# Rebalancing chunk 0's high-half rounding, chunk 4's first layer norm and the order of the final chunks across the scalar, vector and GpSimd queues

A Trainium2 kernel in raw Bass, reviewed for correctness before it was run.

## The reference

~~~python
import numpy as np
import jax
import jax.numpy as jnp
def _softmax(x, axis=-1):
    return jax.nn.softmax(x, axis=axis)
def _gelu(x):
    return jax.nn.gelu(x, approximate=True)
def _silu(x):
    return jax.nn.silu(x)
def _sigmoid(x):
    return jax.nn.sigmoid(x)
def _layernorm(x, axis=-1, eps=1e-05):
    m = jnp.mean(x, axis=axis, keepdims=True)
    v = jnp.var(x, axis=axis, keepdims=True)
    return (x - m) / jnp.sqrt(v + eps)
def _scatter_add(tgt, idx, src, axis=0):
    return tgt.at[idx].add(src)
def _segment_sum(src, seg, n):
    return jax.ops.segment_sum(src, seg, n)
kernel_name = 'mk_seq_preln_d1_jaxref_r4_8f208d'
def setup_inputs(seed: int=0):
    np.random.seed(seed)
    _w = jnp.asarray
    def _L0_attn_setup():
        import jax, jax.numpy as jnp
        import numpy as np
        DIM = 256
        B, T = (4, 1024)
        CAP = 10.0
        EPS_N = 1e-06
        EPS_RMS = 1e-08
        def softcap(x, a=CAP):
            return a * jnp.tanh(x / a)
        key = jax.random.key(seed)
        k1, k2 = jax.random.split(key)
        x = jax.random.normal(k1, (B, T, DIM), dtype=jnp.float32)
        W = jax.random.normal(k2, (DIM, 4 * DIM), dtype=jnp.float32) / np.sqrt(DIM)
        b = jnp.zeros((4 * DIM,), dtype=jnp.float32)
        input_bias = -jnp.ones((DIM,), dtype=jnp.float32)
        scale = jnp.ones((DIM,), dtype=jnp.float32)
        return {'x': x, 'W': W, 'b': b, 'input_bias': input_bias, 'scale': scale}
    _L0_attn_in = _L0_attn_setup()
    def _L0_ffn_setup():
        import jax, jax.numpy as jnp
        import numpy as np
        B, S, H, F, G = (8, 512, 256, 1024, 128)
        EPS = 1e-05
        def _dequant(q, scales, g):
            K, N = q.shape
            w = (q.astype(jnp.float32) - 128.0).reshape(K // g, g, N) * scales[:, None, :]
            return w.reshape(K, N)
        key = jax.random.key(seed)
        ks = jax.random.split(key, 8)
        x = jax.random.normal(ks[0], (B, S, H), dtype=jnp.float32)
        ln_gamma = jnp.ones((H,), jnp.float32)
        ln_beta = jnp.zeros((H,), jnp.float32)
        fc1_q = jax.random.randint(ks[1], (H, F), 0, 64, dtype=jnp.int32)
        fc2_q = jax.random.randint(ks[2], (F, H), 0, 64, dtype=jnp.int32)
        fc1_scales = jax.random.uniform(ks[3], (H // G, F), jnp.float32) * 0.02 + 0.001
        fc2_scales = jax.random.uniform(ks[4], (F // G, H), jnp.float32) * 0.02 + 0.001
        fc1_bias = jax.random.normal(ks[5], (F,), jnp.float32) * 0.02
        fc2_bias = jax.random.normal(ks[6], (H,), jnp.float32) * 0.02
        return {'x': x, 'ln_gamma': ln_gamma, 'ln_beta': ln_beta, 'fc1_q': fc1_q, 'fc1_scales': fc1_scales, 'fc1_bias': fc1_bias, 'fc2_q': fc2_q, 'fc2_scales': fc2_scales, 'fc2_bias': fc2_bias}
    _L0_ffn_in = _L0_ffn_setup()
    _d = {'L0_attn_x': _L0_attn_in['x'], 'L0_attn_W': _L0_attn_in['W'], 'L0_attn_b': _L0_attn_in['b'], 'L0_attn_input_bias': _L0_attn_in['input_bias'], 'L0_attn_scale': _L0_attn_in['scale'], 'L0_ffn_ln_gamma': _L0_ffn_in['ln_gamma'], 'L0_ffn_ln_beta': _L0_ffn_in['ln_beta'], 'L0_ffn_fc1_q': _L0_ffn_in['fc1_q'], 'L0_ffn_fc1_scales': _L0_ffn_in['fc1_scales'], 'L0_ffn_fc1_bias': _L0_ffn_in['fc1_bias'], 'L0_ffn_fc2_q': _L0_ffn_in['fc2_q'], 'L0_ffn_fc2_scales': _L0_ffn_in['fc2_scales'], 'L0_ffn_fc2_bias': _L0_ffn_in['fc2_bias']}
    _x0 = _d['L0_attn_x']
    _d['L0_attn_x'] = jax.random.normal(jax.random.fold_in(jax.random.key(seed), 1), (2, 2048, 256), dtype=_x0.dtype)
    del _x0
    return _d
def reference(L0_attn_x, L0_attn_W, L0_attn_b, L0_attn_input_bias, L0_attn_scale, L0_ffn_ln_gamma, L0_ffn_ln_beta, L0_ffn_fc1_q, L0_ffn_fc1_scales, L0_ffn_fc1_bias, L0_ffn_fc2_q, L0_ffn_fc2_scales, L0_ffn_fc2_bias):
    def _L0_attn_ref(x, W, b, input_bias, scale):
        import jax, jax.numpy as jnp
        import numpy as np
        DIM = 256
        B, T = (4, 1024)
        CAP = 10.0
        EPS_N = 1e-06
        EPS_RMS = 1e-08
        def softcap(x, a=CAP):
            return a * jnp.tanh(x / a)
        pre = jnp.einsum('btd,df->btf', x, W) + b
        i_pre, f_pre, o_pre, z = jnp.split(pre, 4, axis=-1)
        i_gate = softcap(i_pre + input_bias)
        f_gate = -jax.nn.softplus(f_pre)
        o_sig = jax.nn.sigmoid(o_pre)
        tz = jnp.tanh(z)
        seq = (jnp.swapaxes(i_gate, 0, 1), jnp.swapaxes(f_gate, 0, 1), jnp.swapaxes(o_sig, 0, 1), jnp.swapaxes(tz, 0, 1))
        c0 = jnp.zeros((x.shape[0], DIM), dtype=x.dtype)
        n0 = jnp.zeros_like(c0)
        m0 = jnp.zeros_like(c0)
        def step(carry, inp):
            c, n, m = carry
            i_t, f_t, o_t, tz_t = inp
            m_next = jnp.maximum(f_t + m, i_t)
            i_s = jnp.exp(i_t - m_next)
            f_s = jnp.exp(f_t + m - m_next)
            c = f_s * c + i_s * tz_t
            n = f_s * n + i_s
            h = o_t * (c / (n + EPS_N))
            return ((c, n, m_next), h)
        _, hs = jax.lax.scan(step, (c0, n0, m0), seq)
        out = jnp.swapaxes(hs, 0, 1)
        rms = jnp.sqrt(jnp.mean(jnp.square(out), axis=-1, keepdims=True) + EPS_RMS)
        out = out / rms * scale
        return out
    def _L0_ffn_ref(x, ln_gamma, ln_beta, fc1_q, fc1_scales, fc1_bias, fc2_q, fc2_scales, fc2_bias):
        import jax, jax.numpy as jnp
        import numpy as np
        B, S, H, F, G = (8, 512, 256, 1024, 128)
        EPS = 1e-05
        def _dequant(q, scales, g):
            K, N = q.shape
            w = (q.astype(jnp.float32) - 128.0).reshape(K // g, g, N) * scales[:, None, :]
            return w.reshape(K, N)
        residual = x
        mu = jnp.mean(x, axis=-1, keepdims=True)
        var = jnp.mean(jnp.square(x - mu), axis=-1, keepdims=True)
        h = (x - mu) * jax.lax.rsqrt(var + EPS) * ln_gamma + ln_beta
        hf = h.reshape(-1, H)
        w1 = _dequant(fc1_q, fc1_scales, G)
        y = hf @ w1 + fc1_bias
        y = jax.nn.silu(y)
        w2 = _dequant(fc2_q, fc2_scales, G)
        z = y @ w2 + fc2_bias
        return residual + 0.5 * z.reshape(residual.shape)
    x = L0_attn_x
    x = x + _L0_attn_ref(_layernorm(x, axis=-1), L0_attn_W, L0_attn_b, L0_attn_input_bias, L0_attn_scale)
    x = x + _L0_ffn_ref(_layernorm(x, axis=-1), L0_ffn_ln_gamma, L0_ffn_ln_beta, L0_ffn_fc1_q, L0_ffn_fc1_scales, L0_ffn_fc1_bias, L0_ffn_fc2_q, L0_ffn_fc2_scales, L0_ffn_fc2_bias)
    return x
_drawn_inputs = setup_inputs
def setup_inputs(seed=0):
    import zlib
    import numpy as np
    out = dict(_drawn_inputs(seed))
    spreads = {'L0_attn_b': (0.0, 0.1),
     'L0_attn_input_bias': (-1.0, 0.2),
     'L0_attn_scale': (1.0, 0.2),
     'L0_ffn_ln_gamma': (1.0, 0.2),
     'L0_ffn_ln_beta': (0.0, 0.1)}
    factors = {}
    for name, (base, spread) in spreads.items():
        noise = np.random.default_rng([zlib.crc32(name.encode()), seed]).standard_normal(out[name].shape)
        drawn = base * np.exp(spread * noise) if base else spread * noise
        out[name] = jnp.asarray(drawn.astype(out[name].dtype))
    for name, factor in factors.items():
        out[name] = (out[name] * factor).astype(out[name].dtype)
    return out
~~~

## The kernel before

This version passed the check below.

Parts that the change does not touch are left out, as marked.

~~~python
from contextlib import ExitStack
import concourse.bass as bass
from concourse import mybir
F32 = mybir.dt.float32
F32R = mybir.dt.float32r
I32 = mybir.dt.int32
ALU = mybir.AluOpType
ACT = mybir.ActivationFunctionType
P = 128
SEQS, STEPS, D = 2, 2048, 256
GATES, F = 4 * D, 1024
T = 512
TT = T // P
CHUNKS = SEQS * STEPS // T
KD = D // P
KF = F // P
GJ = GATES // P
CAP = 10.0
EPS_N, EPS_RMS, EPS_LN = 1e-6, 1e-8, 1e-5
ZERO_POINT = 128.0
GATE_ORDER = [0, 1, 2, 3, 6, 7, 4, 5]
I_TILES, F_TILES, Z_TILES, O_TILES = (0, 1), (2, 3), (4, 5), (6, 7)
COL_B, COL_IB, COL_GAMMA, COL_BETA, COL_B1 = 0, GJ, GJ + KD, GJ + 2 * KD, GJ + 3 * KD
COLS = COL_B1 + KF
XBUFS = 5
YBUFS = 4
# ... lines 27 to 30 left out
def layer(nc, x, w_gates, cols, scale_row, fc1_q, fc1_scales, fc2_q, fc2_scales, b2_row, out):
    x_view = x.rearrange("s (c t p) d -> s c p t d", t=TT, p=P)
    out_view = out.rearrange("s (c t p) d -> s c p t d", t=TT, p=P)
    with ExitStack() as ctx:
        def sb(name, shape, dt=F32):
            return ctx.enter_context(nc.sbuf_tensor(name, shape, dt))
        def ps(name, shape):
            return ctx.enter_context(nc.psum_tensor(name, shape, F32))
        def sem(name):
            return ctx.enter_context(nc.semaphore(name))
# ... lines 41 to 54 left out
        col = sb("col", [P, COLS])
        gate_bias = sb("gate_bias", [P, GJ])
        b1_all = sb("b1_all", [P, KF])
        scale_bc = sb("scale_bc", [P, D])
# ... lines 59 to 65 left out
        gt_lo = sb("gt_lo", [P, KD, T], F32R)
        y = sb("y", [P, YBUFS, T])
        y_hi = sb("y_hi", [P, KF, T], F32R)
        y_lo = sb("y_lo", [P, KF, T], F32R)
        rec = [sb(f"rec{s}", [P, 3, KD, T]) for s in range(2)]
# ... lines 71 to 107 left out
        def xt(c):
            return [y_hi[:, 0:KD], y_lo[:, 0:KD]] if c == 1 else [xt_hi[:], xt_lo[:]]
        ident_ready, half_ready = sem("ident_ready"), sem("half_ready")
        wg_in = [sem(f"wg_in{k}") for k in range(KD)]
# ... lines 112 to 133 left out
        gt_ready, gt_hi_done, gt_lo_done = sem("gt_ready"), sem("gt_hi_done"), sem("gt_lo_done")
        fc1_done, silu_done = sem("fc1_done"), sem("silu_done")
        y_hi_done, y_lo_done = sem("y_hi_done"), sem("y_lo_done")
        fc2_done, final_done = sem("fc2_done"), sem("final_done")
        block = ctx.enter_context(nc.Block())
# ... lines 139 to 173 left out
        def _(pe):
            def three_passes(dst, w_pair, w_at, a_pair, a_at, start, stop):
# ... lines 176 to 178 left out
                return pe.matmul(dst, wl[w_at], ah[a_at], start=False, stop=stop)
            def gates(c, tiles):
                x_hi, x_lo = xt(c)
                for j in tiles:
# ... lines 183 to 188 left out
                    elif c == 3 and j < 2:
                        pe.wait_ge(silu_done, at(0, 8, j + 3))
                    elif c >= 3:
                        pe.wait_ge(silu_done, at(c - 3, 8, j + 5))
                    elif c == 2 and j < 2:
                        pe.wait_ge(gate_done, at(1, 8, j + 3))
# ... lines 195 to 214 left out
            def fc1(c, tiles):
                for j in tiles:
                    if c == 0 and j in (4, 5):
                        pe.wait_ge(b1_ready, 1)
                    elif c == 0 and j >= 6:
                        pe.wait_ge(silu_done, at(0, 8, j - 5))
                    elif j >= 4:
                        pe.wait_ge(silu_done, at(c, 8, j - 3))
                    elif exists(c + 2):
                        pe.wait_ge(gate_done, at(c + 2, 8, j + 5))
                    else:
                        pe.wait_ge(silu_done, at(c - 1, 8, j + 5))
                    dst = fc1_bank(c, j)
                    f = slice(j * P, j * P + P)
# ... lines 229 to 244 left out
            def fc2(c, tiles):
                for n in tiles:
                    u = n // 2
                    if n % 2 == 0:
                        if c >= 1:
                            pe.wait_ge(final_done, at(c - 1, 2, u + 1))
                        elif n == 0:
                            pe.wait_ge(silu_done, at(0, 8, 6))
                            pe.wait_ge(w2_ready, 1)
                    for k in range(KF):
                        if n == 0:
                            pe.wait_ge(y_lo_done, at(c, 8, k + 1))
                        ins = three_passes(fc2_out(c, n), (y_hi, y_lo), (slice(None), k, slice(n * P, n * P + P)),
                                           (w2_hi, w2_lo), (slice(None), k), k == 0, k == KF - 1)
                    if n % 2 or (c == CHUNKS - 1 and n == 2):
                        ins.then_inc(fc2_done, 1)
            def fc2_both(c, half):
                for k in range(KF):
                    for u in range(2):
# ... lines 264 to 267 left out
                        n = 2 * u + half
                        ins = three_passes(z_ps[:, u, half], (y_hi, y_lo), (slice(None), k, slice(n * P, n * P + P)),
                                           (w2_hi, w2_lo), (slice(None), k), k == 0, k == KF - 1)
                        if half and k == KF - 1:
# ... lines 272 to 311 left out
            for n in range(TT):
                pe.wait_ge(xn_done, n + 1)
                for k in range(KD):
                    ins = pe.transpose(t_ps[:, k, n * P:(n + 1) * P], xn[:, n, k * P:(k + 1) * P], ident[:])
                    if n == TT - 1:
                        ins.then_inc(xt_ready, 1)
            gates(0, range(0, 5))
            x_turned(1)
            gates(0, range(5, GJ))
            gates(1, range(0, 7))
            x_turned(2)
            gates(1, range(7, GJ))
            gates(2, range(0, 2))
            h_turned(0)
            gates(2, range(2, GJ))
            shifted_bias()
            g_turned(0)
            fc1(0, range(0, 6))
            x_turned(3)
            fc1(0, range(6, KF))
            gates(3, range(0, 2))
            h_turned(1)
            gates(3, range(2, GJ))
            fc2(0, range(0, 3))
            g_turned(1)
# ... lines 337 to 342 left out
            for t in range(4, CHUNKS - 1):
                gates(t, range(GJ))
                fc2(t - 3, range(0, 2))
                g_turned(t - 2)
# ... lines 347 to 350 left out
                fc1(t - 2, range(2, KF))
            gates(7, range(GJ))
            fc2(4, range(0, 2))
            g_turned(5)
# ... lines 355 to 369 left out
        def _(act):
            def gates(c, tiles):
                s = c % 2
                for j in tiles:
# ... lines 374 to 425 left out
            def silu_alone(c, tiles):
                for j in tiles:
                    act.wait_ge(fc1_done, at(c, 8, j + 1))
                    if c >= 1 or j >= YBUFS:
                        act.wait_ge(y_lo_done, at(c, 8, j + 1 - YBUFS))
                    act.activation(y[:, j % YBUFS], fc1_bank(c, j), ACT.Silu, bias=b1_all[:, j:j + 1]
                                   ).then_inc(silu_done, 1)
            def silu(c, tiles):
                for j in tiles:
                    act.wait_ge(fc1_done, at(c, 8, j + 1))
                    if c >= 1 or j >= YBUFS:
                        act.wait_ge(y_lo_done, at(c, 8, j + 1 - YBUFS))
                    act.activation(y[:, j % YBUFS], fc1_bank(c, j), ACT.Silu, bias=b1_all[:, j:j + 1]
                                   ).then_inc(silu_done, 1)
                    act.wait_ge(silu_done, at(c, 8, j + 1))
                    act.activation(y_hi[:, j], y[:, j % YBUFS], ACT.Copy).then_inc(y_hi_done, 1)
            act.dma_start(rows[:, 0, 2:TT], x_view[0, 0, :, 2:TT]).then_inc(x_landed[0], 16)
            act.dma_start(wg_raw[:, 1], w_gates[P:2 * P, :]).then_inc(wg_in[1], 16)
            act.preload_act_table_set("sigmoid_and_others")
            for k in range(KD):
                act.wait_ge(wg_in[k], 16)
                act.activation(wg_hi[:, k], wg_raw[:, k], ACT.Copy).then_inc(wg_split_hi, 1)
            x_high(0)
            act.wait_ge(bias_ready, 3)
            gates(0, I_TILES)
            act.preload_act_table_set("natural_log_exp_and_others")
            exp_i(0)
            act.preload_act_table_set("sigmoid_and_others")
            gates(0, F_TILES)
            x_high(1)
            gates(0, range(4, 7))
            act.wait_ge(w1_scaled, 1)
            act.activation(w1_hi[:, 1], w1_f[:, 1], ACT.Copy).then_inc(w1_rounded, 1)
            gates(0, range(7, GJ))
            x_normalised(2)
            gates(1, I_TILES)
            act.preload_act_table_set("natural_log_exp_and_others")
            reciprocal(0)
            exp_i(1)
            act.preload_act_table_set("sigmoid_and_others")
            gates(1, F_TILES)
            x_high(2)
            gates(1, range(4, GJ))
            gates(2, I_TILES)
            square_sums(0)
            gates(2, range(2, GJ))
            g_normalised(0)
            g_high(0)
            act.preload_act_table_set("natural_log_exp_and_others")
            reciprocal(1)
            exp_i(2)
            x_normalised(3)
            act.preload_act_table_set("silu_and_others")
            act.wait_ge(b1_ready, 1)
            silu(0, range(0, 2))
            x_high(3)
            silu(0, range(2, 4))
            silu_alone(0, range(4, KF))
            gates(3, range(0, 1))
            square_sums(1)
            gates(3, range(1, 2))
            act.preload_act_table_set("sigmoid_and_others")
            gates(3, range(2, GJ))
            act.preload_act_table_set("natural_log_exp_and_others")
            exp_i(3)
            g_normalised(1)
            x_normalised(4)
            g_high(1)
            reciprocal(2)
            act.preload_act_table_set("silu_and_others")
            silu(1, range(0, 2))
            x_high(4)
            silu(1, range(2, 5))
            square_sums(2)
            silu(1, range(5, KF))
            act.preload_act_table_set("sigmoid_and_others")
            for t in range(4, CHUNKS - 1):
                if t == 4:
                    gates(t, range(GJ))
                    act.preload_act_table_set("natural_log_exp_and_others")
                    x_normalised(t + 1)
                    g_high(t - 2)
                    reciprocal(t - 1)
                    exp_i(t)
                else:
                    gates(t, range(0, 7))
                    x_normalised(t + 1)
                    gates(t, range(7, GJ))
                    act.preload_act_table_set("natural_log_exp_and_others")
                    reciprocal(t - 1)
                    exp_i(t)
                    g_high(t - 2)
                act.preload_act_table_set("silu_and_others")
                x_high(t + 1)
                silu(t - 2, range(0, 2))
                square_sums(t - 1)
                silu(t - 2, range(2, KF))
                act.preload_act_table_set("sigmoid_and_others")
            gates(7, range(GJ))
            act.preload_act_table_set("natural_log_exp_and_others")
            reciprocal(6)
            exp_i(7)
            g_high(5)
            act.preload_act_table_set("silu_and_others")
            square_sums(6)
            silu(5, range(KF))
            g_normalised(6)
            act.preload_act_table_set("natural_log_exp_and_others")
            reciprocal(7)
            g_high(6)
            act.preload_act_table_set("silu_and_others")
            silu(6, range(0, 2))
            square_sums(7)
            silu(6, range(2, KF))
            g_high(7)
            silu(7, range(KF))
        @block.vector
        def _(dve):
            def ln1_sums(c):
                b = c % XBUFS
                if c == 0:
                    dve.wait_ge(x_half_landed, 16)
                else:
                    dve.wait_ge(x_landed[b], at(c // XBUFS, 16, 16))
                for n in range(TT):
                    if c == 0 and n == 2:
                        dve.wait_ge(x_landed[0], 16)
                    dve.bn_stats(bn1[:, n], rows[:, b, n]).then_inc(ln1_stat, 1)
            def ln1_means(c):
                s = c % 2
                dve.wait_ge(ln1_stat, at(c, 10, TT))
                for n in range(TT):
                    dve.bn_aggr(mv1[:, n], bn1[:, n]).then_inc(ln1_stat, 1)
                dve.wait_ge(ln1_stat, at(c, 10, 2 * TT))
                if c >= 2:
                    dve.wait_ge(ln1_r, at(c - 2, 2, 2))
                dve.tensor_scalar(ve1[:, s], mv1[:, :, 1], EPS_LN, None, ALU.add).then_inc(ln1_stat, 1)
                dve.tensor_scalar(nm1[:, s], mv1[:, :, 0], -1.0, None, ALU.mult).then_inc(ln1_stat, 1)
            def ln1(c):
                ln1_sums(c)
                ln1_means(c)
            def x_normalised(c):
                dve.wait_ge(ln1_r, at(c, 2, 2))
                if c >= 1:
                    dve.wait_ge(xt_ready, at(c - 1, 2, 2))
                for n in range(TT):
                    dve.tensor_scalar(xn[:, n], rows[:, c % XBUFS, n], r1[:, c % 2, n:n + 1], nr1[:, c % 2, n:n + 1],
                                      ALU.mult, ALU.add).then_inc(xn_done, 1)
# ... lines 574 to 585 left out
            def maximum(c, blocks):
# ... lines 587 to 594 left out
                for k in blocks:
                    dve.tensor_tensor_scan(rec[s][:, 0, k], f_gate[:, s, k], rec[s][:, 1, k], carry[:, s, 0, k:k + 1],
                                           ALU.mult, ALU.max).then_inc(max_done, 1)
            def denominators(c, blocks):
                s = c % 2
                dve.wait_ge(iz_ready, at(c, 1, 1))
# ... lines 601 to 611 left out
            def numerators(c, blocks=range(KD)):
# ... lines 613 to 619 left out
                dve.tensor_copy(carry[:, s, 2], rec[s][:, 2, :, T - 1]).then_inc(carried, 1)
            def input_times_z(c):
                r = rec[c % 2]
                dve.wait_ge(i_ready, at(c, 1, 1))
# ... lines 624 to 634 left out
            def refined(c):
                v = rec[c % 2][:, 1]
                dve.wait_ge(newton_done, at(c, 2, 1))
                dve.scalar_tensor_tensor(out=v, in0=rec[c % 2][:, 0], scalar=2.0, in1=v, op0=ALU.subtract,
                                         op1=ALU.mult, reverse0=True).then_inc(newton_done, 1)
            def h(c):
                dve.wait_ge(newton_done, at(c, 2, 2))
                dve.wait_ge(oc_ready, at(c, 1, 1))
                dve.tensor_tensor(rec[c % 2][:, 0], rec[c % 2][:, 1], rec[c % 2][:, 2], ALU.mult).then_inc(h_done, 1)
            def mean_square(c):
                dve.wait_ge(sq_done, at(c, 4, 4))
                dve.tensor_scalar(meansq[:, c % 2], sumsq[:, c % 2], 1.0 / D, EPS_RMS, ALU.mult, ALU.add
                                  ).then_inc(ms_ready, 1)
            def h_scaled(c):
                dve.wait_ge(rrms_ready, at(c, 1, 1))
                for n in range(TT):
                    dve.scalar_tensor_tensor(out=g[:, n], in0=t_ps[:, n // 2, n % 2 * D:n % 2 * D + D],
                                             scalar=rrms[:, c % 2, n:n + 1], in1=scale_bc[:],
                                             op0=ALU.mult, op1=ALU.mult).then_inc(hs_done, 1)
            def residual(c):
                b = c % XBUFS
                dve.wait_ge(hs_done, at(c, 4, 4))
                dve.wait_ge(xn_done, at(c, 4, 4))
                dve.tensor_tensor(rows[:, b], rows[:, b], g[:], ALU.add).then_inc(x1_done, 1)
            def ln2_sums(c):
                dve.wait_ge(x1_done, at(c, 1, 1))
                for n in range(TT):
                    dve.bn_stats(bn2[:, n], rows[:, c % XBUFS, n]).then_inc(ln2_stat, 1)
            def ln2(c):
                s = c % 2
                dve.wait_ge(ln2_stat, at(c, 11, TT))
                for n in range(TT):
                    dve.bn_aggr(mv2[:, n], bn2[:, n]).then_inc(ln2_stat, 1)
                dve.wait_ge(ln2_stat, at(c, 11, 2 * TT))
                if c >= 2:
                    dve.wait_ge(base_r, at(c - 2, 3, 3))
                dve.tensor_scalar(ve2[:, s, 1], mv2[:, :, 1], 1.0 + EPS_LN, EPS_LN * EPS_LN, ALU.mult, ALU.add
                                  ).then_inc(ln2_stat, 1)
                dve.tensor_scalar(nm2[:, s], mv2[:, :, 0], -1.0, None, ALU.mult).then_inc(ln2_stat, 1)
                dve.tensor_scalar(ve2[:, s, 0], mv2[:, :, 1], EPS_LN, None, ALU.add).then_inc(ln2_stat, 1)
            def y_low(c, tiles):
                for j in tiles:
                    dve.wait_ge(y_hi_done, at(c, 8, j + 1))
                    dve.tensor_tensor(y_lo[:, j], y[:, j % YBUFS], y_hi[:, j].bitcast(F32), ALU.subtract
                                      ).then_inc(y_lo_done, 1)
            def base_bias(c):
                b = c % XBUFS
                dve.wait_ge(b2_halved, 1)
                dve.wait_ge(base_done, at(c, 5, 4))
                dve.tensor_tensor(rows[:, b], rows[:, b], b2_bc[:].unsqueeze(1).to_broadcast([P, TT, D]), ALU.add
                                  ).then_inc(base_done, 1)
            def last_final(n):
                b = (CHUNKS - 1) % XBUFS
                dve.wait_ge(fc2_done, at(CHUNKS - 1, 2, n))
                dve.wait_ge(base_done, at(CHUNKS - 1, 5, 5))
                dve.scalar_tensor_tensor(out=rows[:, b, n], in0=fc2_out(CHUNKS - 1, n), scalar=0.5, in1=rows[:, b, n],
                                         op0=ALU.mult, op1=ALU.add).then_inc(final_done, 1)
            def final(c, u):
                b = c % XBUFS
                dve.wait_ge(fc2_done, at(c, 2, u + 1))
                dve.wait_ge(base_done, at(c, 5, 5))
                dve.scalar_tensor_tensor(out=rows[:, b, 2 * u:2 * u + 2], in0=z_ps[:, u], scalar=0.5,
                                         in1=rows[:, b, 2 * u:2 * u + 2], op0=ALU.mult, op1=ALU.add
                                         ).then_inc(final_done, 1)
            dve.memset(minus_half[:], -0.5).then_inc(half_ready, 1)
            dve.memset(carry[:, :, 0], 1.0).then_inc(carry_zeroed, 1)
            dve.memset(carry[:, :, 1:3], 0.0).then_inc(carry_zeroed, 1)
            ln1(0)
            x_normalised(0)
            for k in range(KD):
                dve.wait_ge(wg_split_hi, k + 1)
                dve.tensor_tensor(wg_lo[:, k], wg_raw[:, k], wg_hi[:, k].bitcast(F32), ALU.subtract
                                  ).then_inc(wg_split_lo, 1)
            x_low(0)
            dve.wait_ge(col_in, 16)
            dve.scalar_tensor_tensor(out=gate_bias[:, 0:2], in0=col[:, 0:2], scalar=1.0,
                                     in1=col[:, COL_IB:COL_IB + KD], op0=ALU.mult, op1=ALU.add).then_inc(bias_ready, 1)
            dve.tensor_scalar(gate_bias[:, 2:4], col[:, 2:4], -1.0, None, ALU.mult)
            dve.tensor_copy(gate_bias[:, 4:6], col[:, 6:8])
            dve.tensor_copy(gate_bias[:, 6:8], col[:, 4:6]).then_inc(bias_ready, 1)
            dve.wait_ge(bias_ready, 2)
            dve.tensor_scalar(gate_bias[:, 0:2], gate_bias[:, 0:2], 1.0 / CAP, None, ALU.mult).then_inc(bias_ready, 1)
            ln1(1)
            ln1(2)
            x_normalised(1)
            dve.wait_ge(q1_in, 16)
            dve.wait_ge(s1_in, 16)
            dve.scalar_tensor_tensor(out=w1_f, in0=q1[:], scalar=-ZERO_POINT, in1=s1[:],
                                     op0=ALU.add, op1=ALU.mult).then_inc(w1_scaled, 1)
            dve.wait_ge(w1_scaled, 1)
            dve.tensor_copy(w1_hi[:, 0], w1_f[:, 0]).then_inc(w1_rounded, 1)
            maximum(0, range(KD))
            x_low(1)
            denominators(0, range(KD))
            divisor(0)
            numerators(0)
            newton(0)
            refined(0)
            o_times_c(0)
            x_low(2)
            h(0)
            dve.wait_ge(w1_rounded, KD)
            dve.tensor_tensor(w1_lo[:], w1_f, w1_hi[:].bitcast(F32), ALU.subtract).then_inc(w1_ready, 1)
            maximum(1, range(0, 1))
            mean_square(0)
            ln1_sums(3)
            dve.wait_ge(row_in, 16)
            h_scaled(0)
            residual(0)
            ln2_sums(0)
            ln2(0)
            ln1_means(3)
            maximum(1, range(1, KD))
            denominators(1, range(KD))
            dve.wait_ge(beta_w1, 1)
            dve.tensor_tensor(b1_all[:], z_ps[:, 0, 0, 0:KF], col[:, COL_B1:COL_B1 + KF], ALU.add
                              ).then_inc(b1_ready, 1)
            divisor(1)
            g_low(0)
            numerators(1)
            o_times_c(1)
            newton(1)
            refined(1)
            h(1)
            input_times_z(2)
            y_low(0, range(0, 2))
            x_low(3)
            dve.wait_ge(q2_in, 16)
            dve.wait_ge(s2_in, 16)
            dve.scalar_tensor_tensor(out=w2_f, in0=q2[:], scalar=-ZERO_POINT, in1=s2,
                                     op0=ALU.add, op1=ALU.mult).then_inc(w2_scaled, 1)
            y_low(0, range(2, KF))
            ln1(4)
            mean_square(1)
            dve.wait_ge(w2_rounded, 1)
            dve.tensor_tensor(w2_lo[:], w2_f, w2_hi[:].bitcast(F32), ALU.subtract).then_inc(w2_ready, 1)
            h_scaled(1)
            residual(1)
            ln2_sums(1)
            ln2(1)
            maximum(2, range(KD))
            denominators(2, range(KD))
            divisor(2)
            numerators(2, range(0, 1))
            g_low(1)
            numerators(2, range(1, KD))
            newton(2)
            o_times_c(2)
            refined(2)
            y_low(1, range(0, 1))
            h(2)
            y_low(1, range(1, 2))
            x_low(4)
            base_bias(0)
            y_low(1, range(2, 3))
            mean_square(2)
            y_low(1, range(3, 4))
            final(0, 0)
            h_scaled(2)
            y_low(1, range(4, 5))
            residual(2)
            y_low(1, range(5, 6))
            final(0, 1)
            ln2_sums(2)
            y_low(1, range(6, 7))
            ln2(2)
            y_low(1, range(7, KF))
            maximum(3, range(KD))
            for t in range(4, CHUNKS - 1):
                if t == 4:
                    ln1(t + 1)
                    denominators(t - 1, range(KD))
                    divisor(t - 1)
                    numerators(t - 1)
                    o_times_c(t - 1)
                    g_low(t - 2)
                    newton(t - 1)
                    refined(t - 1)
                    h(t - 1)
                    x_low(t + 1)
                    base_bias(t - 3)
                    final(t - 3, 0)
                    y_low(t - 2, range(0, 1))
                    input_times_z(t)
                    y_low(t - 2, range(1, 2))
                else:
                    y_low(t - 3, range(6, KF))
                    ln1(t + 1)
                    if t == 5:
                        maximum(t - 1, range(KD))
                    denominators(t - 1, range(KD))
                    divisor(t - 1)
                    numerators(t - 1)
                    o_times_c(t - 1)
                    base_bias(t - 3)
                    newton(t - 1)
                    refined(t - 1)
                    g_low(t - 2)
                    h(t - 1)
                    final(t - 3, 0)
                    input_times_z(t)
                    x_low(t + 1)
                    maximum(t, range(KD))
                    y_low(t - 2, range(0, 2))
                mean_square(t - 1)
                final(t - 3, 1)
                y_low(t - 2, range(2, 3))
                h_scaled(t - 1)
                y_low(t - 2, range(3, 4))
                residual(t - 1)
                y_low(t - 2, range(4, 5))
                ln2_sums(t - 1)
                y_low(t - 2, range(5, 6))
                ln2(t - 1)
            y_low(4, range(6, KF))
            denominators(6, range(KD))
            divisor(6)
            numerators(6)
            o_times_c(6)
            base_bias(4)
            newton(6)
            refined(6)
            h(6)
            g_low(5)
            input_times_z(7)
            maximum(7, range(KD))
            final(4, 0)
            denominators(7, range(KD))
            divisor(7)
            final(4, 1)
            mean_square(6)
            y_low(5, range(0, 1))
            h_scaled(6)
            y_low(5, range(1, 2))
            residual(6)
            y_low(5, range(2, 3))
            ln2_sums(6)
            y_low(5, range(3, 4))
            ln2(6)
            y_low(5, range(4, KF))
            numerators(7)
            base_bias(5)
            o_times_c(7)
            newton(7)
            g_low(6)
            refined(7)
            h(7)
            final(5, 0)
            final(5, 1)
            y_low(6, range(0, 1))
            base_bias(6)
            y_low(6, range(1, 2))
            mean_square(7)
            y_low(6, range(2, 3))
            h_scaled(7)
            y_low(6, range(3, 4))
            residual(7)
            y_low(6, range(4, 5))
            ln2_sums(7)
            ln2(7)
            y_low(6, range(5, KF))
            g_low(7)
            final(6, 0)
            final(6, 1)
            base_bias(7)
            y_low(7, range(KF))
            final(7, 0)
            last_final(2)
            last_final(3)
        @block.gpsimd
        def _(pool):
            def ln1_root(c):
                s = c % 2
                pool.wait_ge(ln1_stat, at(c, 10, 10))
                if c >= 2:
                    pool.wait_ge(xn_done, at(c - 2, 4, 4))
                pool.tensor_tensor(r1[:, s], ve1[:, s], minus_half[:], ALU.pow).then_inc(ln1_r, 1)
                pool.wait_ge(ln1_r, at(c, 2, 1))
                pool.tensor_tensor(nr1[:, s], nm1[:, s], r1[:, s], ALU.mult).then_inc(ln1_r, 1)
            def input_times_z(c):
                r = rec[c % 2]
                pool.wait_ge(i_ready, at(c, 1, 1))
                pool.wait_ge(gate_done, at(c, 8, 6))
                pool.tensor_tensor(r[:, 2], r[:, 2], r[:, 1], ALU.mult).then_inc(iz_ready, 1)
            def y_high(c, j):
                pool.wait_ge(silu_done, at(c, 8, j + 1))
                pool.tensor_copy(y_hi[:, j], y[:, j % YBUFS]).then_inc(y_hi_done, 1)
            def rms_root(c):
                pool.wait_ge(ms_ready, at(c, 1, 1))
                pool.tensor_tensor(rrms[:, c % 2], meansq[:, c % 2], minus_half[:], ALU.pow).then_inc(rrms_ready, 1)
            def ln2_root(c):
                s = c % 2
                pool.wait_ge(ln2_stat, at(c, 11, 11))
                if c >= 1:
                    pool.wait_ge(g_done, at(c - 1, 4, 4))
                pool.tensor_tensor(r2[:, 1], ve2[:, s, 1], minus_half[:], ALU.pow).then_inc(ln2_r, 1)
                pool.wait_ge(ln2_r, at(c, 2, 1))
                pool.tensor_tensor(nr2[:, 1], nm2[:, s], r2[:, 1], ALU.mult).then_inc(ln2_r, 1)
            def g_normalised(c):
                pool.wait_ge(ln2_r, at(c, 2, 2))
                for n in range(TT):
                    pool.tensor_scalar(g[:, n], rows[:, c % XBUFS, n], r2[:, 1, n:n + 1], nr2[:, 1, n:n + 1],
                                       ALU.mult, ALU.add).then_inc(g_done, 1)
            def base(c):
                s, b = c % 2, c % XBUFS
                pool.wait_ge(ln2_stat, at(c, 11, 11))
                if c >= 1:
                    pool.wait_ge(base_done, at(c - 1, 5, 4))
                pool.tensor_tensor(r2[:, 0], ve2[:, s, 0], minus_half[:], ALU.pow).then_inc(base_r, 1)
                pool.wait_ge(base_r, at(c, 3, 1))
                pool.tensor_tensor(nr2[:, 0], nm2[:, s], r2[:, 0], ALU.mult).then_inc(base_r, 1)
                pool.tensor_scalar(up2[:], r2[:, 0], 1.0, None, ALU.add).then_inc(base_r, 1)
                pool.wait_ge(base_r, at(c, 3, 3))
                pool.wait_ge(g_done, at(c, 4, 4))
                for n in range(TT):
                    pool.tensor_scalar(rows[:, b, n], rows[:, b, n], up2[:, n:n + 1], nr2[:, 0, n:n + 1],
                                       ALU.mult, ALU.add).then_inc(base_done, 1)
            pool.memset(ident[:], 0.0).then_inc(ident_ready, 1)
            pool.wait_ge(ident_ready, 1)
            pool.affine_select(out=ident[:], in_=ident[:], compare_op=ALU.not_equal, fill=1.0, base=0,
                               pattern=[[-1, P]], channel_multiplier=1).then_inc(ident_ready, 1)
            pool.wait_ge(half_ready, 1)
            ln1_root(0)
            ln1_root(1)
            ln1_root(2)
            input_times_z(0)
            pool.wait_ge(b2_in, 16)
            pool.tensor_scalar(b2_bc[:], b2_bc[:], 0.5, 0.0, ALU.mult, ALU.add).then_inc(b2_halved, 1)
            rms_root(0)
            pool.wait_ge(x1_done, at(0, 1, 1))
            input_times_z(1)
            ln2_root(0)
            ln1_root(3)
            for j in range(4, KF):
                y_high(0, j)
            pool.wait_ge(w2_scaled, 1)
            pool.tensor_copy(w2_hi[:], w2_f).then_inc(w2_rounded, 1)
            ln1_root(4)
            rms_root(1)
            ln2_root(1)
            base(0)
            pool.wait_ge(h_done, at(2, 1, 1))
            input_times_z(3)
            rms_root(2)
            ln2_root(2)
            g_normalised(2)
            for t in range(4, CHUNKS - 1):
                ln1_root(t + 1)
                base(t - 3)
                rms_root(t - 1)
                ln2_root(t - 1)
                g_normalised(t - 1)
            base(4)
            base(5)
            rms_root(6)
            ln2_root(6)
            base(6)
            rms_root(7)
            ln2_root(7)
            g_normalised(7)
            base(7)
def kernel(L0_attn_x, L0_attn_W, L0_attn_b, L0_attn_input_bias, L0_attn_scale, L0_ffn_ln_gamma, L0_ffn_ln_beta,
           L0_ffn_fc1_q, L0_ffn_fc1_scales, L0_ffn_fc1_bias, L0_ffn_fc2_q, L0_ffn_fc2_scales, L0_ffn_fc2_bias):
    import numpy as np
    import concourse.bacc as bacc
    from concourse.bass_utils import run_bass_kernel_spmd
    def by_partition(v):
        return np.asarray(v).reshape(-1, P).T
    arrays = {
        "x": np.asarray(L0_attn_x),
        "w_gates": np.asarray(L0_attn_W),
        "cols": np.ascontiguousarray(np.concatenate([by_partition(v) for v in (
            L0_attn_b, L0_attn_input_bias, L0_ffn_ln_gamma, L0_ffn_ln_beta, L0_ffn_fc1_bias)], axis=1)),
        "scale_row": np.asarray(L0_attn_scale),
        "fc1_q": np.asarray(L0_ffn_fc1_q),
        "fc1_scales": np.asarray(L0_ffn_fc1_scales),
        "fc2_q": np.asarray(L0_ffn_fc2_q),
        "fc2_scales": np.asarray(L0_ffn_fc2_scales),
        "b2_row": np.asarray(L0_ffn_fc2_bias),
    }
    nc = bacc.Bacc("TRN2", target_bir_lowering=False, num_devices=1)
    args = [nc.dram_tensor(n, a.shape, mybir.dt.from_np(a.dtype), kind="ExternalInput").ap() for n, a in arrays.items()]
    out = nc.dram_tensor("out", (SEQS, STEPS, D), F32, kind="ExternalOutput").ap()
    layer(nc, *args, out)
    r = run_bass_kernel_spmd(nc, [arrays], core_ids=[0])
    return r.results[0]["out"]
~~~

## The change

The change takes stalls out of a hand-scheduled, software-pipelined kernel. The rounding of the last four SiLU tiles of chunk 0 moves from GpSimd to the vector engine, next to the subtraction that uses it, so GpSimd can round the second FFN weight sooner. Chunk 4's layer-norm statistics are split so that chunk 1's root-mean-square path goes first on both engines. In the tail, chunk 6's reciprocal and chunk 7's exponential start before chunk 7's output-gate tiles, and the vector queue is reordered to feed the recurrence and the normalisation earlier.

~~~diff
--- before.py
+++ after.py
@@ -520,12 +520,14 @@
                 silu(t - 2, range(0, 2))
                 square_sums(t - 1)
                 silu(t - 2, range(2, KF))
                 act.preload_act_table_set("sigmoid_and_others")
-            gates(7, range(GJ))
+            gates(7, range(0, 6))
             act.preload_act_table_set("natural_log_exp_and_others")
             reciprocal(6)
             exp_i(7)
+            act.preload_act_table_set("sigmoid_and_others")
+            gates(7, range(6, GJ))
             g_high(5)
             act.preload_act_table_set("silu_and_others")
             square_sums(6)
             silu(5, range(KF))
@@ -676,8 +678,11 @@
                 for j in tiles:
                     dve.wait_ge(y_hi_done, at(c, 8, j + 1))
                     dve.tensor_tensor(y_lo[:, j], y[:, j % YBUFS], y_hi[:, j].bitcast(F32), ALU.subtract
                                       ).then_inc(y_lo_done, 1)
+            def y_high(c, j):
+                dve.wait_ge(silu_done, at(c, 8, j + 1))
+                dve.tensor_copy(y_hi[:, j], y[:, j % YBUFS]).then_inc(y_hi_done, 1)
             def base_bias(c):
                 b = c % XBUFS
                 dve.wait_ge(b2_halved, 1)
                 dve.wait_ge(base_done, at(c, 5, 4))
@@ -762,17 +767,21 @@
             dve.wait_ge(q2_in, 16)
             dve.wait_ge(s2_in, 16)
             dve.scalar_tensor_tensor(out=w2_f, in0=q2[:], scalar=-ZERO_POINT, in1=s2,
                                      op0=ALU.add, op1=ALU.mult).then_inc(w2_scaled, 1)
-            y_low(0, range(2, KF))
-            ln1(4)
+            y_low(0, range(2, 4))
+            for j in range(4, KF):
+                y_high(0, j)
+                y_low(0, range(j, j + 1))
             mean_square(1)
+            ln1_sums(4)
             dve.wait_ge(w2_rounded, 1)
             dve.tensor_tensor(w2_lo[:], w2_f, w2_hi[:].bitcast(F32), ALU.subtract).then_inc(w2_ready, 1)
             h_scaled(1)
             residual(1)
             ln2_sums(1)
             ln2(1)
+            ln1_means(4)
             maximum(2, range(KD))
             denominators(2, range(KD))
             divisor(2)
             numerators(2, range(0, 1))
@@ -850,29 +859,29 @@
             denominators(6, range(KD))
             divisor(6)
             numerators(6)
             o_times_c(6)
-            base_bias(4)
             newton(6)
             refined(6)
             h(6)
+            input_times_z(7)
+            base_bias(4)
             g_low(5)
-            input_times_z(7)
             maximum(7, range(KD))
+            denominators(7, range(KD))
             final(4, 0)
-            denominators(7, range(KD))
+            mean_square(6)
             divisor(7)
-            final(4, 1)
-            mean_square(6)
             y_low(5, range(0, 1))
             h_scaled(6)
             y_low(5, range(1, 2))
+            final(4, 1)
             residual(6)
-            y_low(5, range(2, 3))
+            y_low(5, range(2, 4))
             ln2_sums(6)
-            y_low(5, range(3, 4))
+            y_low(5, range(4, 5))
             ln2(6)
-            y_low(5, range(4, KF))
+            y_low(5, range(5, KF))
             numerators(7)
             base_bias(5)
             o_times_c(7)
             newton(7)
@@ -915,11 +924,8 @@
                 r = rec[c % 2]
                 pool.wait_ge(i_ready, at(c, 1, 1))
                 pool.wait_ge(gate_done, at(c, 8, 6))
                 pool.tensor_tensor(r[:, 2], r[:, 2], r[:, 1], ALU.mult).then_inc(iz_ready, 1)
-            def y_high(c, j):
-                pool.wait_ge(silu_done, at(c, 8, j + 1))
-                pool.tensor_copy(y_hi[:, j], y[:, j % YBUFS]).then_inc(y_hi_done, 1)
             def rms_root(c):
                 pool.wait_ge(ms_ready, at(c, 1, 1))
                 pool.tensor_tensor(rrms[:, c % 2], meansq[:, c % 2], minus_half[:], ALU.pow).then_inc(rrms_ready, 1)
             def ln2_root(c):
@@ -964,15 +970,13 @@
             pool.wait_ge(x1_done, at(0, 1, 1))
             input_times_z(1)
             ln2_root(0)
             ln1_root(3)
-            for j in range(4, KF):
-                y_high(0, j)
             pool.wait_ge(w2_scaled, 1)
             pool.tensor_copy(w2_hi[:], w2_f).then_inc(w2_rounded, 1)
-            ln1_root(4)
             rms_root(1)
             ln2_root(1)
+            ln1_root(4)
             base(0)
             pool.wait_ge(h_done, at(2, 1, 1))
             input_times_z(3)
             rms_root(2)
~~~

## The check

The check is the build for the chip, then a run in the instruction-level simulator with its race detector on. The run must end, and the outputs must be finite and agree with the reference within bounds. The ways it can end:

A. it passes
B. a data race: two accesses to the same memory (SBUF, PSUM or DRAM) that nothing orders, a PSUM bank conflict among them
C. a semaphore race: a wait that different increments can meet, or an increment or clear that is not ordered with a wait and can change what the wait sees
D. deadlock or hang: instructions wait on each other for ever, whether the build finds the cycle, the simulator stops, or the run times out
E. NaN or inf turns up in an output or on the way
F. wrong values: finite, but they differ from the reference by more than the check allows
G. a read of memory that was never written or still holds another tile's data, or an access out of bounds
H. the build refuses the kernel: no space, an operand or instruction that the hardware rules do not allow, or a check of the builder such as low-precision accumulation
I. the chip stops the program with an error

## The review, before the run

`at(c, n, k)` is read as `n*c + k`.

**y_hi, y_lo, y in chunk 0.** `y_hi_done` takes increments 1–4 from ACT's `silu(0, …)` and 5–8 from the vector engine.
- `y_low(0, range(2, 4))` waits for 4 before `y_high(0, 4)` runs, so the two groups are ordered.
- Increment 9 comes from `silu(1, 0)` behind `fc1_done` 9. PE issues `fc2(0, range(0, 3))` before chunk 1's fc1, and its n = 0 pass waits for `y_lo_done` 8. Increment 9 therefore cannot overtake 5–8.
- `silu_alone(0, 7)` needs `y_lo_done` 4, which is issued before `y_high(0, 4)`, so there is no cycle.
- Each `y_low(0, j)` still waits for `y_hi_done` j+1, so the same-engine read after write is covered by a semaphore. The Trainium skill's "VectorE: DVE Perf Modes" says program order alone does not make that safe.
- The fp32 to float32r copy on the vector engine is already used for `w1_hi[:, 0]`.

**w2.** GpSimd reaches `pool.tensor_copy(w2_hi[:], w2_f)` earlier, still behind `w2_scaled`. `w2_lo` still waits for `w2_rounded`. The vector order from `w2_f` to `w2_lo` is kept, and the y tiles were already written between them, so no alias with those tiles is newly exposed.

**ln1(4).** `ln1_sums(4)` takes `ln1_stat` to 44 and `ln1_means(4)` takes it to 50. Nothing else increments it between, and chunk 3 already uses this split.
- GpSimd now runs `rms_root(1)`, `ln2_root(1)`, `ln1_root(4)`. The vector engine produces `mean_square(1)`, `ln2(1)`, `ln1_means(4)` in the same order.
- Leaving `ln1_root(4)` in its old place would have deadlocked against `h_scaled(1)`; it was moved.
- ACT's `x_normalised(4)` follows `g_normalised(1)`, which already needs `ln2_root(1)`.
- Reuse of `ve1` and `r1` is guarded by `ln1_r` 6 and `xn_done` 12.

**ACT tail.** After `gates(7, range(0, 6))`, `gate_done` is 62, which `input_times_z(7)` needs, and both i tiles exist for `exp_i(7)`.
- `reciprocal(6)` needs `divisor(6)`, which the vector engine reaches without tiles 6 and 7.
- `fc1(5, 2)` and `fc1(5, 3)` wait for `gate_done` 63 and 64. These come later but are still reached.
- The sigmoid table set is preloaded again before the o tiles. `g_high(5)` follows the gates as before and precedes `g_low(5)`'s use.

**Vector tail.** `final(4, 1)` now follows `y_low(5, 0)`, `h_scaled(6)` and `y_low(5, 1)`.
- PE waits for chunk 4's `final_done` only in `fc2(5, …)`, which needs all of `y_low(5)`. No cycle.
- `y_lo[:, 0]` is rewritten before the vector engine has waited for `fc2_done` 10. The write still follows `y_hi_done` 41, and ACT's `y_hi[:, 0]` write already had to come after fc2(4). The t = 5 and 6 trips use the same order.
- `g_low(5)` precedes `h_scaled(6)`, so `g` and `t_ps` are free. `mean_square(6)` moves earlier and releases GpSimd sooner.

**Least trusted: `base_done` in the tail.** It stands at 24 after `base(4)`. `base(5)` waits only for 24, so its increments can reach 25 before `base_bias(4)` adds its own. `final(4, 0)` waits for 25 and may be released by `base(5)`.
- This looseness is in the passing version too, where `base(4)` and `base(5)` are equally adjacent.
- The data order must then come from another vector self-wait. Before, `refined(6)` with `newton_done` supplied it. Now `maximum(7)` and `denominators(7)` stand between.
- The unseen part of `denominators` very likely waits on its own or the maximum's scans to save the carry, which would prove `base_bias(4)` complete. On an in-order queue the values are right anyway, most likely, since other vector instructions stand between.

**Other.** No new shapes, dtypes or uninitialised reads appear. `final_done` keeps its order, so the output DMAs are unaffected. Numerics are unchanged.

Chances: A 82%, B 6%, C 5%, D 4%, E 0.5%, F 1%, G 0.5%, H 0.5%, I 0.5%.

Forecast: A

## The result

The version failed with a semaphore race.

~~~text
SemaphoreRace: DVE (I-3605) waits for semaphore $161 base_done >= 25, which can be met by Pool (I-3953) (incremented it to 25) and also by DVE (I-3589) (incremented it to 29): on hardware the wait may pass after either.
~~~

## The repair

A later version passed the same check. Against the failing version:

~~~diff
--- before.py
+++ after.py
@@ -124,19 +124,19 @@
         pre_done, gate_done = sem("pre_done"), sem("gate_done")
         i_ready, iz_ready = sem("i_ready"), sem("iz_ready")
         max_done, den_done, num_done, carried = (sem(n) for n in ("max_done", "den_done", "num_done", "carried"))
         denom_ready, recip_done = sem("denom_ready"), sem("recip_done")
         oc_ready = sem("oc_ready")
         newton_done, h_done, ht_ready = sem("newton_done"), sem("h_done"), sem("ht_ready")
         sq_done, ms_ready, rrms_ready = sem("sq_done"), sem("ms_ready"), sem("rrms_ready")
         hs_done, x1_done = sem("hs_done"), sem("x1_done")
         ln2_stat, ln2_r, g_done = sem("ln2_stat"), sem("ln2_r"), sem("g_done")
-        base_r, base_done = sem("base_r"), sem("base_done")
+        base_r, base_done, biased = sem("base_r"), sem("base_done"), sem("biased")
         gt_ready, gt_hi_done, gt_lo_done = sem("gt_ready"), sem("gt_hi_done"), sem("gt_lo_done")
         fc1_done, silu_done = sem("fc1_done"), sem("silu_done")
         y_hi_done, y_lo_done = sem("y_hi_done"), sem("y_lo_done")
         fc2_done, final_done = sem("fc2_done"), sem("final_done")
         block = ctx.enter_context(nc.Block())
         @block.sync
         def _(sp):
             def load_x(c):
                 if c >= XBUFS:
@@ -679,31 +679,31 @@
                     dve.wait_ge(y_hi_done, at(c, 8, j + 1))
                     dve.tensor_tensor(y_lo[:, j], y[:, j % YBUFS], y_hi[:, j].bitcast(F32), ALU.subtract
                                       ).then_inc(y_lo_done, 1)
             def y_high(c, j):
                 dve.wait_ge(silu_done, at(c, 8, j + 1))
                 dve.tensor_copy(y_hi[:, j], y[:, j % YBUFS]).then_inc(y_hi_done, 1)
             def base_bias(c):
                 b = c % XBUFS
                 dve.wait_ge(b2_halved, 1)
-                dve.wait_ge(base_done, at(c, 5, 4))
+                dve.wait_ge(base_done, at(c, 4, 4))
                 dve.tensor_tensor(rows[:, b], rows[:, b], b2_bc[:].unsqueeze(1).to_broadcast([P, TT, D]), ALU.add
-                                  ).then_inc(base_done, 1)
+                                  ).then_inc(biased, 1)
             def last_final(n):
                 b = (CHUNKS - 1) % XBUFS
                 dve.wait_ge(fc2_done, at(CHUNKS - 1, 2, n))
-                dve.wait_ge(base_done, at(CHUNKS - 1, 5, 5))
+                dve.wait_ge(biased, CHUNKS)
                 dve.scalar_tensor_tensor(out=rows[:, b, n], in0=fc2_out(CHUNKS - 1, n), scalar=0.5, in1=rows[:, b, n],
                                          op0=ALU.mult, op1=ALU.add).then_inc(final_done, 1)
             def final(c, u):
                 b = c % XBUFS
                 dve.wait_ge(fc2_done, at(c, 2, u + 1))
-                dve.wait_ge(base_done, at(c, 5, 5))
+                dve.wait_ge(biased, c + 1)
                 dve.scalar_tensor_tensor(out=rows[:, b, 2 * u:2 * u + 2], in0=z_ps[:, u], scalar=0.5,
                                          in1=rows[:, b, 2 * u:2 * u + 2], op0=ALU.mult, op1=ALU.add
                                          ).then_inc(final_done, 1)
             dve.memset(minus_half[:], -0.5).then_inc(half_ready, 1)
             dve.memset(carry[:, :, 0], 1.0).then_inc(carry_zeroed, 1)
             dve.memset(carry[:, :, 1:3], 0.0).then_inc(carry_zeroed, 1)
             ln1(0)
             x_normalised(0)
             for k in range(KD):
@@ -939,19 +939,19 @@
             def g_normalised(c):
                 pool.wait_ge(ln2_r, at(c, 2, 2))
                 for n in range(TT):
                     pool.tensor_scalar(g[:, n], rows[:, c % XBUFS, n], r2[:, 1, n:n + 1], nr2[:, 1, n:n + 1],
                                        ALU.mult, ALU.add).then_inc(g_done, 1)
             def base(c):
                 s, b = c % 2, c % XBUFS
                 pool.wait_ge(ln2_stat, at(c, 11, 11))
                 if c >= 1:
-                    pool.wait_ge(base_done, at(c - 1, 5, 4))
+                    pool.wait_ge(base_done, at(c - 1, 4, 4))
                 pool.tensor_tensor(r2[:, 0], ve2[:, s, 0], minus_half[:], ALU.pow).then_inc(base_r, 1)
                 pool.wait_ge(base_r, at(c, 3, 1))
                 pool.tensor_tensor(nr2[:, 0], nm2[:, s], r2[:, 0], ALU.mult).then_inc(base_r, 1)
                 pool.tensor_scalar(up2[:], r2[:, 0], 1.0, None, ALU.add).then_inc(base_r, 1)
                 pool.wait_ge(base_r, at(c, 3, 3))
                 pool.wait_ge(g_done, at(c, 4, 4))
                 for n in range(TT):
                     pool.tensor_scalar(rows[:, b, n], rows[:, b, n], up2[:, n:n + 1], nr2[:, 0, n:n + 1],
                                        ALU.mult, ALU.add).then_inc(base_done, 1)
~~~

## Which parts matter

Each of these was run through the same check:

- only the part of the repair at lines 133 to 133 (from `base_r, base_done = sem("base_r"), sem("base_done")`) of the failing version: failed with a semaphore race, as before
- only the part of the repair at lines 948 to 948 (from `pool.wait_ge(base_done, at(c - 1, 5, 4))`) of the failing version: failed with a semaphore race, as before
- the repair without its part at lines 688 to 690 (from `dve.wait_ge(base_done, at(c, 5, 4))`) of the failing version: deadlocked ("DeadlockException: Deadlock detected! / simulate(): machine quiescent with 11 timeline(s) still parked — deadlock: /   core 0 I-2475: parked on SemWait { wait: SyncWait { sync_type: semaphore, id: 133, ant_name: Some("ln1_r"), wait_mode: sem_ge_imm, wait_value: Some(12), wait_reg: None }, receive_overhead_ns: 4 }")
- the repair without its part at lines 694 to 694 (from `dve.wait_ge(base_done, at(CHUNKS - 1, 5, 5))`) of the failing version: deadlocked ("DeadlockException: Deadlock detected! / simulate(): machine quiescent with 6 timeline(s) still parked — deadlock: /   core 0 I-106: parked on SemWait { wait: SyncWait { sync_type: semaphore, id: 171, ant_name: Some("final_done"), wait_mode: sem_ge_imm, wait_value: Some(16), wait_reg: None }, receive_overhead_ns: 0 }")
- the repair without its part at lines 700 to 700 (from `dve.wait_ge(base_done, at(c, 5, 5))`) of the failing version: deadlocked ("DeadlockException: Deadlock detected! / simulate(): machine quiescent with 11 timeline(s) still parked — deadlock: /   core 0 I-2475: parked on SemWait { wait: SyncWait { sync_type: semaphore, id: 133, ant_name: Some("ln1_r"), wait_mode: sem_ge_imm, wait_value: Some(12), wait_reg: None }, receive_overhead_ns: 4 }")
- the repair without its part at lines 948 to 948 (from `pool.wait_ge(base_done, at(c - 1, 5, 4))`) of the failing version: deadlocked ("DeadlockException: Deadlock detected! / simulate(): machine quiescent with 31 timeline(s) still parked — deadlock: /   core 0 I-1144: parked on DeviceAcquire { device: Engine { engine: PE, component: WAIT_STAGE }, role: OTHER, parts: DeviceParts { mask: 65535, mode: 0 } }")

## Why

**Counts.** With `at(c, n, k)` read as n·c + k, each chunk adds five to `base_done`. Pool's `base(c)` adds four and the vector engine's `base_bias(c)` adds one. `base_bias(c)` waits for 5c + 4. `final(c, u)` waits for 5c + 5, meaning the fifth increment to be that of `base_bias(c)`. Nothing in the count forces it to be that one.

**The fault.** In the Pool tail `base(4)` and `base(5)` stand next to each other. `base(5)` waits for `base_done` 5·4 + 4 = 24, which `base(4)` itself completes. Its other waits are:
- `ln2_stat` 66, from `ln2(5)` in the trip t = 6;
- `g_done` 24, from Pool's own `g_normalised(5)`;
- its own `base_r`.

All of these are reached before the tail, or on Pool itself. None needs `base_bias(4)`. `base(5)` may therefore add 25, 26, 27 and 28 first. `base(6)` then needs 29, so the next increment can only be `base_bias(4)`, to 29.

These are the two values in the message: Pool "incremented it to 25", DVE "incremented it to 29". The wait for 25 is in `final(4, u)`, the only user of that value. Which of its two calls I-3605 belongs to is not counted out here.

Inside the loop the pair is kept apart. Between `base(t - 3)` and the next trip's `base`, Pool runs `rms_root(t - 1)`. That waits for `mean_square(t - 1)`, which the vector engine issues after `base_bias(t - 3)`.

**What the change did.** It moved `base_bias(4)` from before `newton(6)` to after `input_times_z(7)`, so it runs later. It also no longer precedes `newton(6)`, whose `newton_done` is waited for in `refined(6)` ahead of `final(4, 0)`. The loose count was already in the passing version. Whether that version passed because of this self-wait or because `base_bias(4)` ran first in time is not settled.

**The repair.** It gives `base_bias` its own semaphore, `biased`.
- `base_done` now has Pool as its only source, four per chunk, with thresholds 4c + 4.
- `biased` has the vector engine as its only source, one per chunk in order.
- `final(4, u)` waits for `biased` 5, which only the fifth `base_bias` can supply.

This is a cure: the ambiguous wait no longer exists, and the new vector order is kept.

**The runs of parts.** The declaration alone, and the new threshold in `base` alone, leave the race. Leaving out any one of the four parts other than the declaration deadlocks, because the counts no longer agree:
- Without the `base_bias` part, nobody increments `biased`, and `final(0, 0)` never passes.
- Without the `final` part, `final(0, 0)` wants `base_done` 5 while `base(0)` gives 4. In vector order it stands before `ln1(5)`. In Pool order `ln1_root(5)`, which needs `ln1(5)`, stands before `base(1)`. So the vector engine waits for Pool's `base(1)`, and `base(1)` stands behind a wait for the vector engine's `ln1(5)`. The parked wait for `ln1_r` 12 is chunk 5's value and fits both of these runs.
- Without the `last_final` part, it wants 40 while `base_done` ends at 32, so `final_done` never reaches 16.
- Without the new threshold in `base`, `base(2)` wants 9 while Pool has given 8.

The `y_high` move, the `ln1(4)` split and the ACT split are not touched by the repair and pass with it. Putting `base_bias(4)` back before `newton(6)` might also pass (not run), but would leave the loose count.

## On a chip

The wait really can pass on Pool's increment, but no harm to the values is shown. `base_bias(4)` and `final(4, u)` sit on the same vector queue with at least the scans of `maximum(7)` between them, and the Trainium skill's page "VectorE: DVE Perf Modes" reports that one intervening vector instruction removed the stale read it measured. That is a measurement and not a guarantee, and a wait met by Pool's increment does not protect the read of `rows`.

## The review in hindsight

The review named the mechanism and the wait: "`final(4, 0)` waits for 25 and may be released by `base(5)`". It then chose A and gave C 5%.

Three steps closed the suspicion too early. "This looseness is in the passing version too" is true but no sign of safety, since the change delayed `base_bias(4)`. The review also saw that `refined(6)` with its `newton_done` wait no longer followed it. "very likely waits on its own or the maximum's scans" rested on lines that were not visible. "On an in-order queue the values are right anyway" answers a question about values, and without a guarantee, while the check also asks which increment met a wait.

The visible code was enough to rate C far higher. The waits in `base(5)` need nothing from `base_bias(4)`, so 25 to 28 are free to Pool. The one visible self-wait in `denominators(7)`, on `iz_ready`, is for `input_times_z(7)`, which the change put in front of `base_bias(4)`.

## What to carry to other kernels

When two engines increment one semaphore, check for each threshold that is meant for one engine's increment that the other engine cannot supply it instead; here Pool could run one chunk ahead and did. Repeat this check whenever one of the increments is moved in its queue, and above all in the tail, where a wait that separates two loop trips may be missing. A semaphore with one incrementing engine per meaning removes the question of which engine met the wait, and all waits and increments must then be recounted together: four of the partial repairs deadlocked.
